# Reordering of the tensor engine's first-phase loop: scores, turns, embeddings, patch transposes and warm-up matmuls

A Trainium2 kernel in raw Bass, reviewed for correctness before it was run.

## The reference

~~~python
import numpy as np
import jax
import jax.numpy as jnp
def _softmax(x, axis=-1):
    return jax.nn.softmax(x, axis=axis)
def _gelu(x):
    return jax.nn.gelu(x, approximate=True)
def _silu(x):
    return jax.nn.silu(x)
def _sigmoid(x):
    return jax.nn.sigmoid(x)
def _layernorm(x, axis=-1, eps=1e-05):
    m = jnp.mean(x, axis=axis, keepdims=True)
    v = jnp.var(x, axis=axis, keepdims=True)
    return (x - m) / jnp.sqrt(v + eps)
def _scatter_add(tgt, idx, src, axis=0):
    return tgt.at[idx].add(src)
def _segment_sum(src, seg, n):
    return jax.ops.segment_sum(src, seg, n)
kernel_name = 'mk_audio_tower_d1_tok_audfeat512_r4_bc9121'
def setup_inputs(seed: int=0):
    np.random.seed(seed)
    _w = jnp.asarray
    def _rec_inputs():
        import jax
        import jax.numpy as jnp
        _rk = jax.random.key(seed)
        x = 7.22013e-05 + 1.00017 * jax.random.normal(jax.random.fold_in(_rk, 1), (64, 375, 8), jnp.float32)
        return x
    x = _rec_inputs()
    def _L0_tok_setup():
        import jax, jax.numpy as jnp
        import numpy as np
        PATCH_LENGTH = 16
        STRIDE = 8
        D_MODEL = 128
        N_FEATURES = 8
        key = jax.random.key(seed)
        kx, kw, kb = jax.random.split(key, 3)
        x = jax.random.normal(kx, (64, 1024, N_FEATURES), dtype=jnp.float32)
        in_dim = PATCH_LENGTH * N_FEATURES
        bound = 1.0 / np.sqrt(in_dim)
        W = jax.random.uniform(kw, (in_dim, D_MODEL), dtype=jnp.float32, minval=-bound, maxval=bound)
        b = jax.random.uniform(kb, (D_MODEL,), dtype=jnp.float32, minval=-bound, maxval=bound)
        return {'x': x, 'W': W, 'b': b}
    _L0_tok_all = _L0_tok_setup()
    _L0_tok_in = {k: v for k, v in _L0_tok_all.items() if k in ('W', 'b')}
    del _L0_tok_all
    def _L0_attn_setup():
        import jax, jax.numpy as jnp
        import numpy as np
        HEADS = 8
        DIM = 128
        DH = DIM // HEADS
        M = DIM // 2
        PINV_ITERS = 6
        KER = 33
        EPS_LN = 1e-05
        def _moore_penrose_pinv(x, iters=PINV_ITERS):
            I = jnp.eye(x.shape[-1], dtype=x.dtype)
            denom = jnp.max(jnp.sum(jnp.abs(x), axis=-1)) * jnp.max(jnp.sum(jnp.abs(x), axis=-2))
            z = jnp.swapaxes(x, -1, -2) / denom
            for _ in range(iters):
                xz = x @ z
                z = 0.25 * z @ (13.0 * I - xz @ (15.0 * I - xz @ (7.0 * I - xz)))
            return z
        def _forward(x, gamma, beta, w_qkv, res_kernel, w_out, b_out):
            b, n, d = x.shape
            mu = jnp.mean(x, axis=-1, keepdims=True)
            var = jnp.var(x, axis=-1, keepdims=True)
            normed = (x - mu) / jnp.sqrt(var + EPS_LN) * gamma + beta
            pad = -n % M
            xp = jnp.pad(normed, ((0, 0), (pad, 0), (0, 0)))
            N = n + pad
            qkv = xp @ w_qkv
            q, k, v = jnp.split(qkv, 3, axis=-1)
            to_heads = lambda t: t.reshape(b, N, HEADS, DH).transpose(0, 2, 1, 3)
            q = to_heads(q) * DH ** (-0.5)
            k = to_heads(k)
            v = to_heads(v)
            l = N // M
            q_l = q.reshape(b, HEADS, M, l, DH).mean(axis=3)
            k_l = k.reshape(b, HEADS, M, l, DH).mean(axis=3)
            attn1 = jax.nn.softmax(jnp.einsum('bhnd,bhmd->bhnm', q, k_l), axis=-1)
            attn2 = jax.nn.softmax(jnp.einsum('bhmd,bhld->bhml', q_l, k_l), axis=-1)
            attn3 = jax.nn.softmax(jnp.einsum('bhmd,bhnd->bhmn', q_l, k), axis=-1)
            out = attn1 @ (_moore_penrose_pinv(attn2) @ (attn3 @ v))
            conv = jax.lax.conv_general_dilated(v, res_kernel, window_strides=(1, 1), padding=((KER // 2, KER // 2), (0, 0)), feature_group_count=HEADS, dimension_numbers=('NCHW', 'OIHW', 'NCHW'))
            out = out + conv
            out = out.transpose(0, 2, 1, 3).reshape(b, N, HEADS * DH)
            out = out @ w_out + b_out
            out = out[:, -n:]
            return x + out
        key = jax.random.key(seed)
        ks = jax.random.split(key, 5)
        b, n, d = (4, 2048, DIM)
        inner = HEADS * DH
        x = jax.random.normal(ks[0], (b, n, d), jnp.float32)
        gamma = jnp.ones((d,), jnp.float32)
        beta = jnp.zeros((d,), jnp.float32)
        w_qkv = jax.random.normal(ks[1], (d, inner * 3), jnp.float32) * d ** (-0.5)
        res_kernel = jax.random.normal(ks[2], (HEADS, 1, KER, 1), jnp.float32) * 0.1
        w_out = jax.random.normal(ks[3], (inner, d), jnp.float32) * inner ** (-0.5)
        b_out = jnp.zeros((d,), jnp.float32)
        return dict(x=x, gamma=gamma, beta=beta, w_qkv=w_qkv, res_kernel=res_kernel, w_out=w_out, b_out=b_out)
    _L0_attn_all = _L0_attn_setup()
    _L0_attn_in = {k: v for k, v in _L0_attn_all.items() if k in ('gamma', 'beta', 'w_qkv', 'res_kernel', 'w_out', 'b_out')}
    del _L0_attn_all
    def _L0_ffn_setup():
        import jax, jax.numpy as jnp
        import numpy as np
        B, S, H, E, K = (8, 1024, 128, 8, 2)
        key = jax.random.key(seed)
        ks = jax.random.split(key, 7)
        s_h = 1.0 / np.sqrt(H)
        s_2h = 1.0 / np.sqrt(2 * H)
        return {'x': jax.random.normal(ks[0], (B, S, H), dtype=jnp.float32), 'gate_w': jax.random.uniform(ks[1], (H, E), minval=-s_h, maxval=s_h, dtype=jnp.float32), 'gate_b': jax.random.uniform(ks[2], (E,), minval=-s_h, maxval=s_h, dtype=jnp.float32), 'w1': jax.random.uniform(ks[3], (E, H, 2 * H), minval=-s_h, maxval=s_h, dtype=jnp.float32), 'b1': jax.random.uniform(ks[4], (E, 2 * H), minval=-s_h, maxval=s_h, dtype=jnp.float32), 'w2': jax.random.uniform(ks[5], (E, 2 * H, H), minval=-s_2h, maxval=s_2h, dtype=jnp.float32), 'b2': jax.random.uniform(ks[6], (E, H), minval=-s_2h, maxval=s_2h, dtype=jnp.float32)}
    _L0_ffn_all = _L0_ffn_setup()
    _L0_ffn_in = {k: v for k, v in _L0_ffn_all.items() if k in ('gate_w', 'gate_b', 'w1', 'b1', 'w2', 'b2')}
    del _L0_ffn_all
    return {'x': x, 'L0_tok_W': _L0_tok_in['W'], 'L0_tok_b': _L0_tok_in['b'], 'L0_attn_gamma': _L0_attn_in['gamma'], 'L0_attn_beta': _L0_attn_in['beta'], 'L0_attn_w_qkv': _L0_attn_in['w_qkv'], 'L0_attn_res_kernel': _L0_attn_in['res_kernel'], 'L0_attn_w_out': _L0_attn_in['w_out'], 'L0_attn_b_out': _L0_attn_in['b_out'], 'L0_ffn_gate_w': _L0_ffn_in['gate_w'], 'L0_ffn_gate_b': _L0_ffn_in['gate_b'], 'L0_ffn_w1': _L0_ffn_in['w1'], 'L0_ffn_b1': _L0_ffn_in['b1'], 'L0_ffn_w2': _L0_ffn_in['w2'], 'L0_ffn_b2': _L0_ffn_in['b2']}
def reference(x, L0_tok_W, L0_tok_b, L0_attn_gamma, L0_attn_beta, L0_attn_w_qkv, L0_attn_res_kernel, L0_attn_w_out, L0_attn_b_out, L0_ffn_gate_w, L0_ffn_gate_b, L0_ffn_w1, L0_ffn_b1, L0_ffn_w2, L0_ffn_b2):
    import jax
    import jax.numpy as jnp
    def _L0_tok_ref(x, W, b):
        import jax, jax.numpy as jnp
        import numpy as np
        PATCH_LENGTH = 16
        STRIDE = 8
        D_MODEL = 128
        N_FEATURES = 8
        B, L, C = x.shape
        n_patches = (L - PATCH_LENGTH) // STRIDE + 1
        starts = jnp.arange(n_patches) * STRIDE
        idx = starts[:, None] + jnp.arange(PATCH_LENGTH)[None, :]
        patches = x[:, idx, :]
        patches = patches.reshape(B, n_patches, PATCH_LENGTH * C)
        out = jnp.einsum('bnk,kd->bnd', patches, W) + b
        return out
    def _L0_attn_ref(x, gamma, beta, w_qkv, res_kernel, w_out, b_out):
        import jax, jax.numpy as jnp
        import numpy as np
        HEADS = 8
        DIM = 128
        DH = DIM // HEADS
        M = DIM // 2
        PINV_ITERS = 6
        KER = 33
        EPS_LN = 1e-05
        def _moore_penrose_pinv(x, iters=PINV_ITERS):
            I = jnp.eye(x.shape[-1], dtype=x.dtype)
            denom = jnp.max(jnp.sum(jnp.abs(x), axis=-1)) * jnp.max(jnp.sum(jnp.abs(x), axis=-2))
            z = jnp.swapaxes(x, -1, -2) / denom
            for _ in range(iters):
                xz = x @ z
                z = 0.25 * z @ (13.0 * I - xz @ (15.0 * I - xz @ (7.0 * I - xz)))
            return z
        def _forward(x, gamma, beta, w_qkv, res_kernel, w_out, b_out):
            b, n, d = x.shape
            mu = jnp.mean(x, axis=-1, keepdims=True)
            var = jnp.var(x, axis=-1, keepdims=True)
            normed = (x - mu) / jnp.sqrt(var + EPS_LN) * gamma + beta
            pad = -n % M
            xp = jnp.pad(normed, ((0, 0), (pad, 0), (0, 0)))
            N = n + pad
            qkv = xp @ w_qkv
            q, k, v = jnp.split(qkv, 3, axis=-1)
            to_heads = lambda t: t.reshape(b, N, HEADS, DH).transpose(0, 2, 1, 3)
            q = to_heads(q) * DH ** (-0.5)
            k = to_heads(k)
            v = to_heads(v)
            l = N // M
            q_l = q.reshape(b, HEADS, M, l, DH).mean(axis=3)
            k_l = k.reshape(b, HEADS, M, l, DH).mean(axis=3)
            attn1 = jax.nn.softmax(jnp.einsum('bhnd,bhmd->bhnm', q, k_l), axis=-1)
            attn2 = jax.nn.softmax(jnp.einsum('bhmd,bhld->bhml', q_l, k_l), axis=-1)
            attn3 = jax.nn.softmax(jnp.einsum('bhmd,bhnd->bhmn', q_l, k), axis=-1)
            out = attn1 @ (_moore_penrose_pinv(attn2) @ (attn3 @ v))
            conv = jax.lax.conv_general_dilated(v, res_kernel, window_strides=(1, 1), padding=((KER // 2, KER // 2), (0, 0)), feature_group_count=HEADS, dimension_numbers=('NCHW', 'OIHW', 'NCHW'))
            out = out + conv
            out = out.transpose(0, 2, 1, 3).reshape(b, N, HEADS * DH)
            out = out @ w_out + b_out
            out = out[:, -n:]
            return x + out
        return _forward(x, gamma, beta, w_qkv, res_kernel, w_out, b_out)
    def _L0_ffn_ref(x, gate_w, gate_b, w1, b1, w2, b2):
        import jax, jax.numpy as jnp
        import numpy as np
        B, S, H, E, K = (8, 1024, 128, 8, 2)
        logits = jnp.einsum('bsh,he->bse', x, gate_w) + gate_b
        topk_vals, topk_idx = jax.lax.top_k(logits, K)
        topk_weights = jax.nn.softmax(topk_vals, axis=-1)
        mask = jax.nn.one_hot(topk_idx, E, dtype=topk_weights.dtype)
        weights = jnp.einsum('bske,bsk->bse', mask, topk_weights)
        h = jax.nn.relu(jnp.einsum('bsh,ehf->bsef', x, w1) + b1)
        expert_out = jnp.einsum('bsef,efh->bseh', h, w2) + b2
        return jnp.einsum('bseh,bse->bsh', expert_out, weights)
    h = _L0_tok_ref(x, L0_tok_W, L0_tok_b)
    h = h + _L0_attn_ref(_layernorm(h, axis=-1), L0_attn_gamma, L0_attn_beta, L0_attn_w_qkv, L0_attn_res_kernel, L0_attn_w_out, L0_attn_b_out)
    h = h + _L0_ffn_ref(_layernorm(h, axis=-1), L0_ffn_gate_w, L0_ffn_gate_b, L0_ffn_w1, L0_ffn_b1, L0_ffn_w2, L0_ffn_b2)
    return h
_drawn_inputs = setup_inputs
def setup_inputs(seed=0):
    import zlib
    import numpy as np
    out = dict(_drawn_inputs(seed))
    spreads = {'L0_attn_gamma': (1.0, 0.2), 'L0_attn_beta': (0.0, 0.1), 'L0_attn_b_out': (0.0, 0.1)}
    factors = {'L0_ffn_b1': 6.597, 'L0_ffn_b2': 3.63}
    for name, (base, spread) in spreads.items():
        noise = np.random.default_rng([zlib.crc32(name.encode()), seed]).standard_normal(out[name].shape)
        drawn = base * np.exp(spread * noise) if base else spread * noise
        out[name] = jnp.asarray(drawn.astype(out[name].dtype))
    for name, factor in factors.items():
        out[name] = (out[name] * factor).astype(out[name].dtype)
    return out
~~~

## The kernel before

This version passed the check below.

Parts that the change does not touch are left out, as marked.

~~~python
import concourse.bass as bass
from concourse import mybir
from contextlib import ExitStack
F32 = mybir.dt.float32
U32 = mybir.dt.uint32
ALU = mybir.AluOpType
ACT = mybir.ActivationFunctionType
AX = mybir.AxisListType
RMAX = bass.bass_isa.ReduceOp.max
B, L, C = 64, 375, 8
PATCH, STRIDE = 16, 8
D = PATCH * C
NP = (L - PATCH) // STRIDE + 1
HEADS, DH = 8, 16
M = D // 2
PAD = -NP % M
KER = 33
ITERS = 6
EXPERTS, HID = 8, 256
EPS = 1e-5
NS = NP + 1
HALF = 64
BB = 8
UN = BB // 2
BLOCKS = B // BB
TT = 120
TILES = BB * NP // TT
TN = NP // TILES
BT = TILES * TT
BTP = BT + 8
GR = 4
SL = 2 * UN
NY = NS + DH
NZ = NS + 1
BW = SL * NS
PADW = float(PAD) ** 0.5
RHO = 0.25 ** (1.0 / 3.0)
T_OUT = 0.6875 / RHO
T_IN = 0.84375 / T_OUT
W_IN = 3.5 * RHO / T_IN
WARM_A, WARM_B, WARM_C = 1, 5, 1
CUT = (0, 8, 16, 24, 32)
NG = 4
SLOTS = GR * SL
POINTS = 2 * ITERS
LEAD, TRAIL = (0, 1), (2, 3)
STEPS = BLOCKS * EXPERTS
IDLE = ITERS
BEGIN = ITERS
TAIL = BLOCKS * ITERS
LOOPED = TAIL - BEGIN
CN_ME, CN_MO, CN_ROW, CN_COL, CN_EPS, CN_EPS2, CN_IOTA, CN_W = 128, 129, 130, 131, 132, 133, 134, 144
def wait(eng, sem, value):
    if isinstance(value, int) and value <= 0:
        return
    eng.wait_ge(sem, value)
def wait_apart(eng, met, *waits):
    waits = [(s, v if isinstance(v, int) else eng.to_reg(v)) for s, v in waits]
    eng.wait_ge(*met)
    for s, v in waits:
        wait(eng, s, v)
class Steps:
# ... lines 63 to 66 left out
    def done(self, ins, apart=False):
        ins.then_inc(self.sem, 1)
        self.k += 1
        if apart:
            wait_apart(self.eng, self.met, (self.sem, self.base + self.k))
        else:
            self.eng.wait_ge(self.sem, self.base + self.k)
    def end(self):
        assert self.k == self.per, self.k
def tower(nc, x, tok_w, tok_b, gamma, beta, w_qkv, res_k, w_out, b_out, gate_w, gate_b, w1, b1, w2, b2,
          consts, scratch, out):
    ctx = ExitStack()
    with ctx:
        def sb(name, shape, dt=F32):
            return ctx.enter_context(nc.sbuf_tensor(name, shape, dt))
        def sem(name):
            return ctx.enter_context(nc.semaphore(name))
        bank = [ctx.enter_context(nc.psum_tensor(f"bank{i}", [128, 512], F32)) for i in range(8)]
# ... lines 85 to 124 left out
        E = [sb(f"E{i}", [128, SL, NS]) for i in range(2)]
        X = [sb(f"X{i}", [128, SL, HALF]) for i in range(2)]
        XT = [sb(f"XT{i}", [128, SL, NY + 1]) for i in range(2)]
# ... lines 128 to 140 left out
        P, Q, W, T, PF = part("P"), part("Q"), part("W"), part("T"), part("PF")
        gv = sb("gv", [128, SLOTS, DH])
        bv = sb("bv", [128, UN, D])
        O = sb("O", [128, UN, D])
        OT = sb("OT", [D, BTP])
# ... lines 146 to 195 left out
        N_WA, N_WC = 6, 6
        N_FIRST, N_INIT = 4, 10
# ... lines 198 to 205 left out
        def turned_of(blk):
            return blk - 1 if 0 <= blk - 1 < BLOCKS else None
        def expert_step(i):
            return i - BEGIN if IDLE <= i - BEGIN < IDLE + STEPS else None
        def real(q):
            return (q - IDLE) // EXPERTS, (q - IDLE) % EXPERTS
        PASSES = (BEGIN + IDLE + STEPS) // ITERS + 1
        def step_of(blk, j, g):
            t = blk * POINTS + j - (g in TRAIL)
            return (t // POINTS, t % POINTS // 2, t % 2) if 0 <= t < BLOCKS * POINTS else None
        def rows3(ap, blk, n):
            return ap[:, bass.ds(blk * n, n), :]
        @block.sync
        def _(sp):
# ... lines 220 to 249 left out
            for q in range(LOOPED):
                up_weights(q)
                if q < LOOPED - 1:
                    down_weights(q)
                if q - IDLE > EXPERTS and real(q)[1] == 1:
                    store(real(q)[0] - 1)
            for blk in range(real(LOOPED - 2)[0], BLOCKS):
# ... lines 257 to 259 left out
        def _(pool):
# ... lines 261 to 314 left out
            pool.dma_start(b2_sb[:, :], b2).then_inc(s_wc, 16)
            def body(blk, first=False, more=True):
                for g in range(GR):
                    i = blk * GR + g
                    scale_rows(blk, g)
                    if not (first and g == 0):
                        columns(i - 1, (g - 1) % 2)
                    values(blk, g)
                    if g == 0 and more:
                        roots(blk + 1)
                    if g == 2 and more:
                        residual(blk + 1)
            body(0, True)
            with pool.Fori(1, BLOCKS - 1) as blk:
                body(blk)
            body(BLOCKS - 1, more=False)
            columns(BLOCKS * GR - 1, (GR - 1) % 2)
            pool.wait_ge(s_den, 2)
# ... lines 333 to 351 left out
            for blk in range(BLOCKS + 2):
                for j in range(POINTS):
                    for g in range(NG):
                        step = step_of(blk, j, g)
                        if step and step[2] == 0:
                            linear_term(step[0], step[1], g)
                    for g in range(NG):
                        step = step_of(blk, j, g)
                        if step and step[1:] == (ITERS - 1, 0) and step[0] + 1 < BLOCKS:
                            next_p(step[0] + 1, g)
                    if j == 4 and turned_of(blk) is not None:
                        root2(turned_of(blk))
        @block.scalar
        def _(act):
# ... lines 366 to 372 left out
            act.dma_start(wout_sb[:, :], w_out).then_inc(s_wb, 16)
            def patches(blk):
                act.wait_ge(s_pt, blk + 1)
                wait(act, s_h, blk)
# ... lines 377 to 415 left out
            act.wait_ge(s_init, N_FIRST)
            patches(0)
            normed(0)
            queries_keys(0)
            values(0)
            patches(1)
            exps(0, 0)
            def body(blk, first=False, more=True, ahead=True):
                for g in range(GR):
                    i, late = blk * GR + g, not (first and g == 0)
                    if more and g == 3:
                        queries_keys(blk + 1)
                    if not (first and g < 2):
                        gram_out(i - 2)
                    if late:
                        xt_out(i - 1, (g - 1) % 2)
                    if more and g == 2:
                        normed(blk + 1)
                    if more and g == 3:
                        values(blk + 1)
                    if more or g < 3:
                        exps(i + 1, (g + 1) % 2)
                    if ahead and g == 3:
                        patches(blk + 2)
            body(0, True)
            with act.Fori(1, BLOCKS - 2) as blk:
                body(blk)
            body(BLOCKS - 2, ahead=False)
            body(BLOCKS - 1, more=False, ahead=False)
            last = BLOCKS * GR - 1
            gram_out(last - 1)
# ... lines 447 to 456 left out
            def scaled(blk, k, g):
                n = blk * ITERS + k
                if k == 0:
                    act.wait_ge(s_p0[g], blk + 1)
                else:
                    act.wait_ge(s_p[g], n)
                wait(act, s_t[g], n)
# ... lines 464 to 487 left out
            def relus(q):
                e = real(q)[1]
                b = (q - LOOPED + 1) % 2 if q >= LOOPED else 0
                for f in range(2):
                    act.wait_ge(s_up, 2 * q + f + 1)
                    act.wait_ge(s_dn, q if q > LOOPED else q + 1)
                    act.activation(hT[:, b, f, 0:BT], bank[5 + f][:, 0:BT], ACT.Relu,
                                   bias=b1_sb[:, 2 * e + f:2 * e + f + 1]).then_inc(s_hT, 1)
# ... lines 496 to 502 left out
            for blk in range(PASSES):
                c = turned_of(blk)
                for j in range(POINTS):
                    if c is not None and j == 6 and blk < BLOCKS:
                        xn_here(c)
                    for n, g in enumerate((0, 2, 1, 3)):
                        step = step_of(blk, j + 1, g)
                        if step and step[2] == 0:
                            scaled(step[0], step[1], g)
                        i = blk * ITERS + j // 2
                        if n == 1 and expert_step(i) is not None and j % 2 == (i < TAIL):
                            relus(expert_step(i))
                    if c is not None:
                        if j == 2:
                            attention_rows(c)
                        elif j == 6:
                            if blk == BLOCKS:
                                xn_here(c)
                            xn_out(c)
                        elif j == 8:
                            gate_exp(c)
                        elif j == 10:
                            turned_weights(c)
                    if blk < BLOCKS and j == 9:
                        values_out(blk)
        @block.vector
        def _(dve):
# ... lines 530 to 575 left out
            def subtract(i, b):
                S = bank[4 + b][:, 0:BW].rearrange("p (s n) -> p s n", s=SL)
# ... lines 578 to 584 left out
            def normalise(i, b):
# ... lines 586 to 593 left out
                a2.end()
            def body(blk, first=False, more=True):
                for g in range(GR):
                    i = blk * GR + g
                    normalise(i, g % 2)
                    if more or g < 3:
                        subtract(i + 1, (g + 1) % 2)
                    if more and g == 0:
                        embed(blk + 1)
                    if more and g == 1:
                        norms(blk + 1)
            embed(0)
# ... lines 606 to 608 left out
            with dve.Fori(1, BLOCKS - 1) as blk:
                body(blk)
            body(BLOCKS - 1, more=False)
            dve.wait_ge(s_cs, BLOCKS * GR)
            dve.reduce_max(cmax[:, :], colsum[:, :], AX.X).then_inc(s_dmax, 1)
# ... lines 614 to 635 left out
            def second_half(blk, k, g):
                n = blk * ITERS + k
                dve.wait_ge(s_t[g], n + 1)
                dve.wait_ge(s_ww[g], n + 1)
                if k == ITERS - 1:
                    wait(dve, s_r, 2 * blk - (g in LEAD))
                dve.scalar_tensor_tensor(out=(P if k < ITERS - 1 else PF)[g], in0=T[g], scalar=T_OUT, in1=squared(g),
                                         op0=ALU.mult, op1=ALU.subtract).then_inc(s_p[g], 1)
            def h1(blk):
                dve.wait_ge(s_pr, blk + 1)
                r = resid[:, blk * TILES:(blk + 1) * TILES, :]
                dve.tensor_tensor(out=r, in0=bank[4][0:TT, 0:TILES * D].rearrange("p (t d) -> p t d", t=TILES),
                                  in1=r, op=ALU.add).then_inc(s_h1, 1)
            c1 = Steps(dve, s_d3, 1, (s_cn, 16))
            c2 = Steps(dve, s_d4, 8, (s_cn, 16))
            def third_stats(blk):
                c1.start(blk)
                r = resid[:, blk * TILES:(blk + 1) * TILES, :]
                dve.wait_ge(s_h1, blk + 1)
                ln_stats(lambda t: r[:, t, :], stats2, mv2, c1).then_inc(s_mv2, 1)
            def third_norm(blk):
                r = resid[:, blk * TILES:(blk + 1) * TILES, :]
                dve.wait_ge(s_rstd2, blk + 1)
                wait(dve, s_xnt, blk)
                ln_apply(xn, lambda t: r[:, t, :], mv2, rstd2).then_inc(s_xn, 1)
                c1.end()
            def every(ap, n):
                return ap.unsqueeze(2).broadcast_to([TT, TILES, n])
            def gate(blk):
                c2.start(blk)
                dve.wait_ge(s_gt, blk + 1)
                c2.done(dve.tensor_tensor(
                    out=lg[:, :, :], in0=bank[4][0:TT, 0:TILES * EXPERTS].rearrange("p (t e) -> p t e", t=TILES),
                    in1=gb_sb[0:TT, :].unsqueeze(1).broadcast_to([TT, TILES, EXPERTS]), op=ALU.add), True)
                for t in range(TILES):
                    ins = dve.max(top[:, t, :], lg[:, t, :])
                c2.done(ins)
                dve.tensor_tensor(out=dl[:, :, :], in0=lg[:, :, :], in1=every(top[:, :, 0], EXPERTS),
                                  op=ALU.subtract).then_inc(s_dl, 1)
                for t in range(TILES):
                    ins = dve.max_index(topi[:, t, :], top[:, t, :], lg[:, t, :])
                c2.done(ins)
            def gate_rest(blk):
                c2.done(dve.tensor_copy(topf[:, :, :], topi[:, :, :]))
                places = cn[0:TT, CN_IOTA:CN_IOTA + EXPERTS].unsqueeze(1).broadcast_to([TT, TILES, EXPERTS])
                dve.tensor_tensor(out=oh1[:, :, :], in0=places, in1=every(topf[:, :, 0], EXPERTS), op=ALU.is_equal)
                c2.done(dve.tensor_tensor(out=oh2[:, :, :], in0=places, in1=every(topf[:, :, 1], EXPERTS),
                                          op=ALU.is_equal))
                c2.done(dve.tensor_tensor(out=oh1[:, :, :], in0=oh1[:, :, :], in1=oh2[:, :, :], op=ALU.add))
                dve.wait_ge(s_exg, blk + 1)
                c2.done(dve.tensor_tensor(out=em[:, :, :], in0=ex[:, :, :], in1=oh1[:, :, :], op=ALU.mult))
                dve.reduce_sum(es[:, :], em[:, :, :], AX.X).then_inc(s_es, 1)
                dve.wait_ge(s_es, blk + 1)
                c2.done(dve.reciprocal(er[:, :], es[:, :]))
                c2.end()
            def gate_weights(blk):
                dve.tensor_tensor(out=wt[:, blk * TILES:(blk + 1) * TILES, :], in0=em[:, :, :],
                                  in1=every(er[:, :], EXPERTS), op=ALU.mult).then_inc(s_wt, 1)
                wait(dve, s_wtt, blk)
                dve.tensor_tensor(out=wtF[:, :, :], in0=em[:, :, :], in1=every(er[:, :], EXPERTS),
                                  op=ALU.mult).then_inc(s_wtF, 1)
            def attention_out(blk):
                dve.wait_ge(s_r, 2 * blk + 2)
                dve.tensor_scalar(O[:, :, :].rearrange("p u (g x) -> p g u x", g=GR),
                                  bank[4][:, :].rearrange("p (g u x) -> p g u x", g=GR, u=UN),
                                  1.0 / RHO, None, ALU.mult).then_inc(s_o, 1)
            def add_bias(blk):
                dve.wait_ge(s_b2, blk + 1)
                r = resid[:, blk * TILES:(blk + 1) * TILES, :]
                dve.wait_ge(s_h1, blk + 1)
                dve.tensor_tensor(out=r, in0=bank[4][0:TT, 0:TILES * D].rearrange("p (t d) -> p t d", t=TILES),
                                  in1=r, op=ALU.add).then_inc(s_acc, 1)
            def mix(q):
                blk, e = real(q)
                dve.wait_ge(s_dn, q + 2)
                before = acc
                if e == 0:
                    dve.wait_ge(s_wt, blk + 1)
                    dve.wait_ge(s_acc, blk + 1)
                    dve.wait_ge(s_mix, q + 2)
                    before = resid[:, blk * TILES:(blk + 1) * TILES, :]
                else:
                    dve.wait_ge(s_mix, q + 2)
                dst = acc
                if e == EXPERTS - 1:
                    dst = outb
                    wait(dve, s_out, 16 * TILES * blk)
                y = bank[7][0:TT, 0:TILES * D].rearrange("p (t d) -> p t d", t=TILES)
                for t in range(TILES):
                    ins = dve.scalar_tensor_tensor(out=dst[:, t, :], in0=y[:, t, :], scalar=wt[:, blk * TILES + t, e:e + 1],
                                                   in1=before[:, t, :], op0=ALU.mult, op1=ALU.add)
                ins.then_inc(s_mix, 1)
            for blk in range(PASSES):
                c = turned_of(blk)
                for j in range(POINTS):
                    for g in (0, 2, 1, 3):
                        step = step_of(blk, j, g)
                        if step:
                            (second_half if step[2] else first_half)(step[0], step[1], g)
                    i = blk * ITERS + j // 2
                    if expert_step(i - 1) is not None and j % 2 == (i >= TAIL):
                        mix(expert_step(i - 1))
                    if c is not None:
                        if j == 1:
                            attention_out(c)
                        elif j == 3:
                            h1(c)
                            third_stats(c)
                        elif j == 5:
                            third_norm(c)
                        elif j == 8:
                            gate(c)
                        elif j == 9:
                            gate_rest(c)
                            gate_weights(c)
                        elif j == 11:
                            add_bias(c)
        @block.tensor
        def _(pe):
            def mm(out, lhsT, rhs, start=True, stop=True):
                return pe.matmul(out, lhsT, rhs, start=start, stop=stop, skip_group_check=True)
            met = (s_cn, 16)
            pe.wait_ge(s_psum, 8)
            pe.wait_ge(s_init, N_FIRST)
            pe.wait_ge(s_cn, 16)
            def patches(blk):
                pe.wait_ge(s_pat, 16 * TILES * blk + 16 * TILES)
                wait(pe, s_vals, blk)
                for t in range(TILES):
                    ins = pe.transpose(bank[0][:, t * TT:(t + 1) * TT], pat[:, t, :], ident[0:TT, 0:TT])
                ins.then_inc(s_pt, 1)
            def embed(blk):
                pe.wait_ge(s_patT, blk + 1)
                wait(pe, s_h0, blk)
                for t in range(TILES):
                    ins = mm(bank[2][:, t * D:(t + 1) * D], patT[:, t * TT:t * TT + 128], tokw_sb[:, :])
                ins.then_inc(s_h, 1)
            def normed(blk):
                pe.wait_ge(s_nm, blk + 1)
                for t in range(TILES):
                    ins = pe.transpose(bank[0][:, t * TT:(t + 1) * TT], nm[:, t, :], ident[0:TT, 0:TT])
                ins.then_inc(s_nt, 1)
            def qkv(blk):
                pe.wait_ge(s_normT, blk + 1)
                rhs = normT[:, :, 0:NS]
                mm(bank[2][:, 0:BW].rearrange("p (b n) -> p b n", b=BB), wqkv_sb[:, 0:D], rhs).then_inc(s_q, 1)
                mm(bank[3][:, 0:BW].rearrange("p (b n) -> p b n", b=BB), wqkv_sb[:, D:2 * D], rhs).then_inc(s_k, 1)
                for u in range(UN):
                    ins = mm(bank[0][:, u * D:(u + 1) * D], normT[:, 2 * u:2 * u + 2, :].rearrange("p b n -> p (b n)"),
                             wqkv_sb[:, 2 * D:3 * D])
                ins.then_inc(s_v, 1)
            def scores(blk, g):
                i = blk * GR + g
                if g == 0:
                    pe.wait_ge(s_qk, 3 * blk + 3)
                wait(pe, s_sub, i - 1)
                r = slice(32 * g, 32 * g + 32)
                for b in range(BB):
                    for a, (lo, hi) in enumerate(halves):
                        ins = pe.matmul(bank[4 + g % 2][lo:hi, b * NS:(b + 1) * NS], qeo[r, b, a, :], kT[r, b, :],
                                        start=True, stop=True, skip_group_check=True, tile_position=(32 * g, lo))
                ins.then_inc(s_s, 1)
            def turn(i, b):
                pe.wait_ge(s_x, i + 1)
                wait(pe, s_xte, i)
                for u in range(UN):
                    ins = mm(bank[6][:, 2 * u * NZ:2 * (u + 1) * NZ],
                             X[b][:, 2 * u:2 * u + 2, :].rearrange("p b n -> p (b n)"), turner[:, :])
                ins.then_inc(s_xt, 1)
            def pair(out_bank, c, lhsT, rhs, **flags):
                n = rhs.shape[-1]
                for lo, hi in halves:
                    ins = mm(out_bank[lo:hi, c:c + n], lhsT[lo:hi, :], rhs[lo:hi, :], **flags)
                return ins
            def products(i, b):
                wait_apart(pe, met, (s_xte, i + 1), (s_vx, i + 1), (s_gram, 3 * i))
                for s in range(SL):
                    c = slice(s // 2 * NY, s // 2 * NY + NY)
                    for a, (lo, hi) in enumerate(halves):
                        to = halves[1 - a] if s % 2 else halves[a]
                        ins = mm((bank[1] if s % 2 else bank[7])[to[0]:to[1], c], XT[b][lo:hi, s, DH:NY],
                                 XT[b][lo:hi, s, 0:NY])
                    if s >= SL - 2:
                        ins.then_inc(s_g, 1)
            def keep_warm():
                for _ in range(WARM_A):
                    mm(bank[3][:, 0:3 * D], ident, wqkv_sb[:, :])
            pe.wait_ge(s_wa, 16 * N_WA)
            patches(0)
            embed(0)
            normed(0)
            qkv(0)
            pe.wait_ge(s_turner, 5)
            scores(0, 0)
            patches(1)
            def body(blk, first=False, more=True, ahead=True):
                for g in range(GR):
                    i, late = blk * GR + g, not (first and g == 0)
                    if late:
                        turn(i - 1, (g - 1) % 2)
                    if g < 3:
                        scores(blk, g + 1)
                    elif more:
                        scores(blk + 1, 0)
                    if more and g == 0:
                        embed(blk + 1)
                    if more and g == 2:
                        normed(blk + 1)
                    if late:
                        products(i - 1, (g - 1) % 2)
                    if more and g == 2:
                        qkv(blk + 1)
                    if ahead and g == 3:
                        patches(blk + 2)
                    if g != 2:
                        keep_warm()
            body(0, True)
            with pe.Fori(1, BLOCKS - 2) as blk:
                body(blk)
            body(BLOCKS - 2, ahead=False)
            body(BLOCKS - 1, more=False, ahead=False)
            last = BLOCKS * GR - 1
            turn(last, last % 2)
            products(last, last % 2)
            pe.wait_ge(s_wc, 16 * N_WC)
            pe.wait_ge(s_wb, 16)
            pe.transpose(bank[6][:, 0:2 * EXPERTS], b1_rows[:, :], ident[0:16, 0:16]).then_inc(s_b1t, 1)
            for _ in range(WARM_B):
                mm(bank[5][:, :], ident, w1_sb[:, 0:2, :].rearrange("p e f -> p (e f)"))
            def squares(first, second):
                last = {}
                for s in range(SL):
                    c = slice(s * NS, (s + 1) * NS)
                    for g, t, crossed in first + second:
                        for a, (lo, hi) in enumerate(halves):
                            to = halves[1 - a if crossed else a]
                            last[g] = mm(bank[g][to[0]:to[1], c], t[g][lo:hi, s, :], t[g][lo:hi, s, :])
                for g, t, crossed in first:
                    last[g].then_inc(s_pp[g], 1)
                for g, t, crossed in second:
                    last[g].then_inc(s_ww[g], 1)
            def p_ready(i, blk, g):
                wait_apart(pe, met, (s_p[g], i), (s_p0[g], blk + 1))
            def w_ready(n, g):
                wait_apart(pe, met, (s_w[g], n))
            def even(i, blk, lead=True, trail=True):
                for a, b in zip(LEAD, TRAIL):
                    if lead:
                        p_ready(i, blk, a)
                    if trail:
                        w_ready(i, b)
                    squares([(a, P, True)] * lead, [(b, W, False)] * trail)
            def odd(i, blk):
                for a, b in zip(LEAD, TRAIL):
                    w_ready(i + 1, a)
                    p_ready(i, blk, b)
                    squares([(b, P, True)], [(a, W, False)])
            def turn_out(blk):
                wait_apart(pe, met, (s_o, blk + 1))
                for u in range(UN):
                    ins = pe.transpose(bank[4][:, u * 128:(u + 1) * 128], O[:, u, :], ident)
                ins.then_inc(s_ot, 1)
            def project(blk):
                wait_apart(pe, met, (s_OT, blk + 1))
                for t in range(TILES):
                    ins = mm(bank[4][:, t * D:(t + 1) * D], OT[:, t * TT:t * TT + 128], wout_sb[:, :])
                ins.then_inc(s_pr, 1)
            def third_norm(blk):
                wait_apart(pe, met, (s_xn, blk + 1))
                for t in range(TILES):
                    ins = pe.transpose(bank[4][:, t * TT:(t + 1) * TT], xn[:, t, :], ident[0:TT, 0:TT])
                ins.then_inc(s_xnt, 1)
            def gate(blk):
                wait_apart(pe, met, (s_xnF, blk + 1))
                for t in range(TILES):
                    ins = mm(bank[4][:, t * EXPERTS:(t + 1) * EXPERTS], xnF[:, t * TT:t * TT + 128], gw_sb[:, :])
                ins.then_inc(s_gt, 1)
            def results(blk, part):
                if part == 0:
                    wait_apart(pe, met, (s_acc, blk), (s_gv, 2 * blk + 2))
                for g in (LEAD, TRAIL)[part]:
                    wait_apart(pe, met, (s_p[g], ITERS * blk + ITERS))
                    for s in range(SL):
                        j = g * SL + s
                        pair(bank[4], j * DH, PF[g][:, s, :], gv[:, j, :], start=(j == 0), stop=False)
                    for lo, hi in halves:
                        for a in range(2):
                            h = 2 * g + a
                            dst = bank[4][lo:hi, g * SL * DH:(g + 1) * SL * DH].rearrange("p (u a n) -> p u a n", u=UN, a=2)
                            ins = mm(dst[:, :, a, :], bands[lo:hi, h, :],
                                     bv[lo:hi, :, h * DH:(h + 1) * DH], start=False, stop=True)
                ins.then_inc(s_r, 1)
            pe.wait_ge(s_bands, 2)
            pe.wait_ge(s_init, N_INIT)
            pe.wait_ge(s_vals, BLOCKS)
            pe.wait_ge(s_qk, 3 * BLOCKS)
            pe.wait_ge(s_gram, 3 * BLOCKS * GR)
            def up(q, d, w, *ready):
                wait_apart(pe, met, (s_xnT, d + 1), *ready)
                for f in range(2):
                    wait_apart(pe, met, (s_hT, 2 * q + f + 1))
                    mm(bank[5 + f][:, 0:BT], w[:, f * 128:(f + 1) * 128],
                       xnT[:, bass.ds(d % BLOCKS * BT, BT)]).then_inc(s_up, 1)
            def up_here(q):
                up(q, (q + EXPERTS - IDLE) >> 3, w1c, (s_wup, 16 * q + 16))
            def up_there(q):
                d, e = real(q)
                up(q, d + 1, w1_sb[:, e, :])
            def weights(blk):
                wait_apart(pe, met, (s_wtF, blk + 1))
                for t in range(TILES):
                    ins = pe.transpose(bank[4][0:EXPERTS, t * TT:(t + 1) * TT], wtF[:, t, :], ident[0:TT, 0:TT])
                ins.then_inc(s_wtt, 1)
            def second_bias(blk):
                wait_apart(pe, met, (s_wT, blk + 1))
                for t in range(TILES):
                    ins = mm(bank[4][:, t * D:(t + 1) * D], wT[:, t * TT:t * TT + 128], b2_sb[:, :])
                ins.then_inc(s_b2, 1)
            def down(p, b, w, *ready):
                wait_apart(pe, met, (s_hT, 2 * p + 2), (s_mix, p + 1), *ready)
                for t in range(TILES):
                    for f in range(2):
                        ins = mm(bank[7][:, t * D:(t + 1) * D], hT[:, b, f, t * TT:t * TT + 128],
                                 w[:, f, :], start=(f == 0), stop=(f == 1))
                ins.then_inc(s_dn, 1)
            def down_here(p):
                down(p, 0, w2c, (s_wdn, 16 * p + 16))
            def down_there(q):
                e = real(q)[1]
                down(q + 1, (q - LOOPED + 1) % 2 if q >= LOOPED else 0, w2_sb[:, 2 * e:2 * e + 2, :])
            def warm():
                for _ in range(WARM_C):
                    mm(bank[5][:, :], ident, w1_sb[:, 0:2, :].rearrange("p e f -> p (e f)"))
            def pieces(c, k, j):
                if k == 0:
                    results(c, j)
                elif k == 1:
                    (project if j else turn_out)(c)
                elif k == 3:
                    (gate if j else third_norm)(c)
                elif k == 5:
                    (second_bias if j else weights)(c)
            def chosen(c, k, j):
                with pe.If_eq(pe.to_reg(k & 1), 1):
                    r = pe.to_reg(k)
                    for n in (1, 3, 5):
                        with pe.If_eq(r, n):
                            pieces(c, n, j)
            even(0, 0, trail=False)
            warm()
            odd(0, 0)
            warm()
            with pe.Fori(1, ITERS) as k:
                even(k, 0)
                warm()
                odd(k, 0)
                warm()
            with pe.Fori(1, BLOCKS) as blk:
                i = blk * ITERS
                even(i, blk)
                down_here(i - BEGIN)
                pieces(blk - 1, 0, 0)
                odd(i, blk)
                up_here(i - BEGIN)
                pieces(blk - 1, 0, 1)
                with pe.Fori(1, ITERS) as k:
                    i = blk * ITERS + k
                    even(i, blk)
                    down_here(i - BEGIN)
                    chosen(blk - 1, k, 0)
                    odd(i, blk)
                    up_here(i - BEGIN)
                    chosen(blk - 1, k, 1)
            even(BLOCKS * ITERS, BLOCKS, lead=False)
            for i in range(TAIL, BEGIN + IDLE + STEPS + 1):
                c, k = turned_of(i // ITERS), i % ITERS
                if expert_step(i) is not None:
                    up_there(expert_step(i))
                if c is not None:
                    pieces(c, k, 0)
                down_there(expert_step(i - 1))
                if c is not None:
                    pieces(c, k, 1)
_INS = ['x', 'L0_tok_W', 'L0_tok_b', 'L0_attn_gamma', 'L0_attn_beta', 'L0_attn_w_qkv', 'L0_attn_res_kernel',
        'L0_attn_w_out', 'L0_attn_b_out', 'L0_ffn_gate_w', 'L0_ffn_gate_b', 'L0_ffn_w1', 'L0_ffn_b1',
        'L0_ffn_w2', 'L0_ffn_b2']
def shape_constants():
    import numpy as np
    cn = np.zeros((128, CN_W), np.float32)
    cn[:, 0:128] = np.eye(128)
    p = np.arange(128)
    cn[:, CN_ME] = np.where(p // DH % 2 == 0, DH ** -0.5, 0.0)
    cn[:, CN_MO] = np.where(p // DH % 2 == 1, DH ** -0.5, 0.0)
    cn[:, CN_ROW] = np.where(p % HALF == 0, PADW, 1.0)
    cn[:, CN_COL] = np.where(p % HALF == 0, 1.0 / PADW, np.where(p % HALF < NS, 1.0, 0.0))
    cn[:, CN_EPS] = EPS
    cn[:, CN_EPS2] = EPS ** 2
    cn[:, CN_IOTA:CN_IOTA + EXPERTS] = np.arange(EXPERTS)
    return cn
def kernel(**inputs):
    import numpy as _np
    import concourse.bacc as _bacc
    from concourse.bass_utils import run_bass_kernel_spmd as _run
    nc = _bacc.Bacc("TRN2", target_bir_lowering=False, num_devices=1)
    arrays, args = {}, []
    for name in _INS:
        a = _np.ascontiguousarray(inputs[name])
        arrays[f"in_{name}"] = a
        args.append(nc.dram_tensor(f"in_{name}", a.shape, F32, kind="ExternalInput").ap())
    arrays["in_consts"] = shape_constants()
    consts = nc.dram_tensor("in_consts", (128, CN_W), F32, kind="ExternalInput").ap()
    scratch = nc.dram_tensor("scratch", (HEADS, 2 * NP + 1), F32, kind="Internal").ap()
    out = nc.dram_tensor("out", (B, NP, D), F32, kind="ExternalOutput").ap()
# ... lines 1049 to 1052 left out
~~~

## The change

The change reorders the tensor engine's work inside each group of the attention phase. For g < 3, scores for the next group are issued ahead of the turn, so the vector and scalar engines get their input sooner. The block-level pieces (embed, normed, patches) fill the gap between a turn and its products while the scalar engine evacuates the turn. A warm-up matmul takes that gap only in groups that have no such piece, which keeps the array busy at less cost.

~~~diff
--- before.py
+++ after.py
@@ -830,26 +830,26 @@
             patches(1)
             def body(blk, first=False, more=True, ahead=True):
                 for g in range(GR):
                     i, late = blk * GR + g, not (first and g == 0)
+                    if g < 3:
+                        scores(blk, g + 1)
                     if late:
                         turn(i - 1, (g - 1) % 2)
-                    if g < 3:
-                        scores(blk, g + 1)
-                    elif more:
-                        scores(blk + 1, 0)
                     if more and g == 0:
                         embed(blk + 1)
-                    if more and g == 2:
+                    elif more and g == 2:
                         normed(blk + 1)
+                    elif ahead and g == 3:
+                        patches(blk + 2)
+                    else:
+                        keep_warm()
+                    if g == 3 and more:
+                        scores(blk + 1, 0)
                     if late:
                         products(i - 1, (g - 1) % 2)
                     if more and g == 2:
                         qkv(blk + 1)
-                    if ahead and g == 3:
-                        patches(blk + 2)
-                    if g != 2:
-                        keep_warm()
             body(0, True)
             with pe.Fori(1, BLOCKS - 2) as blk:
                 body(blk)
             body(BLOCKS - 2, ahead=False)
~~~

## The check

The check is the build for the chip, then a run in the instruction-level simulator with its race detector on. The run must end, and the outputs must be finite and agree with the reference within bounds. The ways it can end:

A. it passes
B. a data race: two accesses to the same memory (SBUF, PSUM or DRAM) that nothing orders, a PSUM bank conflict among them
C. a semaphore race: a wait that different increments can meet, or an increment or clear that is not ordered with a wait and can change what the wait sees
D. deadlock or hang: instructions wait on each other for ever, whether the build finds the cycle, the simulator stops, or the run times out
E. NaN or inf turns up in an output or on the way
F. wrong values: finite, but they differ from the reference by more than the check allows
G. a read of memory that was never written or still holds another tile's data, or an access out of bounds
H. the build refuses the kernel: no space, an operand or instruction that the hardware rules do not allow, or a check of the builder such as low-precision accumulation
I. the chip stops the program with an error

## The review, before the run

Sizes used: `BLOCKS` = 8, `GR` = 4, `NS` = 46, `BW` = 368. The bodies run as block 0, blocks 1–5 in `Fori(1, BLOCKS - 2)`, block 6 with `ahead=False`, and block 7 with `more=False, ahead=False`.

**Bank 3, `keep_warm` against the keys (least trust).** `qkv(blk)` puts the keys in `bank[3][:, 0:BW]` and raises `s_k`. `keep_warm` overwrites `bank[3][:, 0:3 * D]`, columns 0–383, which covers all 368 key columns. The scalar engine drains the keys in `queries_keys(blk + 1)`, the first item of its group 3. The tensor engine learns that the drain is over in `scores`, through `pe.wait_ge(s_qk, 3 * blk + 3)` at g == 0.

In the old order `keep_warm` at group 3 stood after `scores(blk + 1, 0)`, so that wait covered it. The new warm-up sits in the `else` of the chain, ahead of `if g == 3 and more: scores(blk + 1, 0)`. Who reaches it:
- Blocks 0–5: g=0 embed, g=1 warm, g=2 normed, g=3 patches. Only g=1 warms, after this block's `scores(blk, 0)` and before the next `qkv`. Safe.
- Block 7: every group warms, but `scores(7, 0)` already waited for `s_qk` 24 and no further `qkv` exists. Safe.
- Block 6, g=3: `ahead` is False, so the `else` runs. The tensor order is `qkv(7)` at the end of g=2, then `turn(26, 0)`, `keep_warm()`, and only then `scores(7, 0)` with its wait for 24.

`turn(26)` is the only possible barrier. It waits for `s_x` ≥ 27 and `s_xte` ≥ 26. Group 26's exponentials are issued by the scalar engine in group 1 of block 6, and `xt_out(25)` in group 2. `queries_keys(7)` comes later, at the head of group 3. Neither wait implies that bank 3 was read. `s_k` orders only the key matmul before the read; it says nothing about the overwrite that follows.

So a tensor write and a scalar read of the same PSUM bytes are unordered. On silicon the Trainium skill's page "PSUM — Partial Sum Buffer" treats such same-bank, same-quadrant overlap as a collision. If the write lands first, block 7's keys become rows of `wqkv_sb`, which would also be a wrong value. The race detector should speak before the comparison does.

**Patches before scores, bank 0.** `patches(blk + 2)` waits for `s_vals` ≥ blk+2, apparently raised by the scalar `values(blk + 1)`. That follows `queries_keys(blk + 1)`, `gram_out(i - 2)` and `xt_out(i - 1)`. Their tensor inputs are `qkv(blk + 1)` and `products(i - 2)` from g=2, and `turn(i - 1)`, which still precedes patches. No cycle appears. The scalar `exps(i + 1)`, which needs the delayed scores, comes after `values`. The hidden bodies leave a small doubt.

**Scores before turn.** `scores(blk, g + 1)` waits for `s_sub` ≥ i, meaning `subtract(i - 1)`, issued by the vector engine in the step of group i−2. That does not need `turn(i - 1)`. Banks 4/5 and 6 are separate. No deadlock and no new overlap.

**Bank 2.** `embed(blk + 1)` still follows `scores(blk, 0)`, so the queries in bank 2 have been drained. Safe.

**Products and bank 6.** `products` still follows `turn(i - 1)` and waits for `s_xte`, `s_vx` and `s_gram`. Banks 1 and 7 keep their guards. Safe.

**Counts.** Each real piece runs as many times as before, so every semaphore keeps its total. `keep_warm` carries no increment. Block 0 still skips turn and products at g=0.

**Shapes, dtypes, numerics.** No operand changes. Warm-up results are never meant to be read.

Chances: A 3%, B 88%, C 1%, D 3%, E 0.5%, F 3%, G 0.5%, H 0.5%, I 0.5%.

Forecast: B

## The result

The version failed with a data race.

~~~text
PsumBankConflict: PSUM bank conflict (core 0): Activation READ(bank3) and the earlier PE WRITE(bank3) both use PSUM bank 3, partitions 0-31, and nothing orders them: the earlier instruction is PE instruction #1100 and engine Activation is only synchronized with PE instructions through #1091. Two engines may not access one 2048-byte PSUM bank within the same 32-partition quadrant at the same time, reads included and whether or not their bytes overlap (here partitions 0-127 on PE and 0-127 on Activation): the bank is one single-ported RAM per partition and the hardware does not arbitrate. On trn2 the NEFF runs to completion and NRT reports TRAINIUM_NC_ERROR_TYPE_PSUM_COLLISION (NRT_EXEC_COMPLETED_WITH_ERR, code 1004), a colliding read can return corrupted data and a colliding Activation or DVE write is mostly dropped; measured for every pairing of a PE write, an Activation read or write and a DVE read or write in one block, clean across quadrants and across banks. Order the two with a semaphore wait, or put them on different banks. (neuron-cc's scheduler fences such pairs, in a pass concourse does not run; Tile serializes the accesses to each PSUM bank.)
Prior Instruction I-5844 :  PE Matmult out=[dt.float32@bank3_set:[[512, 128], [1, 384]]] in=[dt.float32@wqkv_sb_set:[[384, 128], [1, 384]], dt.float32@cn_set:[[144, 128], [1, 128]]] start_tensor_calc=True stop_tensor_calc=True tile_size=(128, 128) tile_position=(0, 0) 
Current Instruction I-1707 : ACT Activation wait:S[s_k]>=8 out=[dt.float32@kT_set:[[368, 128], [1, 368]]] in=[dt.float32@bank3_set:[[512, 128], [1, 368]], 0, 1, 0] func=ActivationFunctionType.Copy  update:S[s_qk]++1
~~~

## The repair

A later version passed the same check. Against the failing version:

~~~diff
--- before.py
+++ after.py
@@ -835,19 +835,19 @@
                         scores(blk, g + 1)
                     if late:
                         turn(i - 1, (g - 1) % 2)
                     if more and g == 0:
                         embed(blk + 1)
                     elif more and g == 2:
                         normed(blk + 1)
                     elif ahead and g == 3:
                         patches(blk + 2)
-                    else:
+                    elif g != 3 or not more:
                         keep_warm()
                     if g == 3 and more:
                         scores(blk + 1, 0)
                     if late:
                         products(i - 1, (g - 1) % 2)
                     if more and g == 2:
                         qkv(blk + 1)
             body(0, True)
             with pe.Fori(1, BLOCKS - 2) as blk:
~~~

## Why

The fault is the place of `keep_warm()` in the new chain of `body`. It is the last `else` after `embed`, `normed` and `patches`, and that chain now stands before `if g == 3 and more: scores(blk + 1, 0)`.

`keep_warm` writes `bank[3][:, 0:3 * D]`, which is columns 0–383 on all 128 partitions. `qkv` leaves the next block's keys in `bank[3][:, 0:BW]`, columns 0–367, and raises `s_k`. The scalar engine copies them to `kT`. The wait that tells the tensor engine that the query and key copies are finished is `pe.wait_ge(s_qk, 3 * blk + 3)`, inside `scores` at g == 0.

In the old order group 3 issued `scores(blk + 1, 0)` and only later `keep_warm()`, so the wait covered the warm-up. In the new order one trip reaches the `else` before that wait. It is `body(BLOCKS - 2, ahead=False)`, block 6, at g=3. There `more` is true, `ahead` is false and g is neither 0 nor 2. Blocks 0–5 take `patches(blk + 2)` at g=3 instead.

The tensor engine's order there is `qkv(7)` at the end of g=2, `turn(26, 0)`, `keep_warm()`, then `scores(7, 0)`. `turn(26, 0)` waits for `s_x` at 27 and `s_xte` at 26. `s_xte` at 26 follows from `xt_out(25)`, which the scalar engine issues in group 2 of block 6. The exponentials of group 26 are issued in its group 1. Both precede `queries_keys(7)`, so neither wait implies that the key copy has run. The lines that raise these two semaphores are not printed, but the run bears this out: the tool message gives the PE write as the earlier instruction.

The tool message agrees. The reader waits for `S[s_k]>=8`, the value raised by `qkv(7)`, writes `kT_set` and adds 1 to `s_qk`. The writer is a matmul of `cn_set` (`ident`) with `wqkv_sb_set`, 384 columns into `bank3_set`, which is `keep_warm`'s operand list.

The instruction numbers fit too, if waits carry no number of their own. With the key matmul at #1091, four value matmuls take #1092–#1095, the four matmuls of `turn` take #1096–#1099, and the warm-up is #1100. The scalar engine is ordered after #1091 by `s_k` and after nothing later.

The repair is the single line `elif g != 3 or not more:` in place of `else:`. It changes only block 6 at g=3, where no warm-up is now issued. The first write to bank 3 after `qkv(7)` is then the warm-up of block 7 at g=0, which follows `scores(7, 0)` and its wait for `s_qk` at 24. The conflicting write is gone, so this cures the fault and does not merely silence the detector. The price is one warm-up matmul.

The repaired version, which passed, keeps the other moves: `scores(blk, g + 1)` before `turn`, and `patches` before `scores(blk + 1, 0)`. Neither is a fault in itself. Moving that one warm-up behind `scores(blk + 1, 0)` should also work by the same ordering (not run).

The evidence does not settle what values the failing version would have produced, because the run stopped at the conflict.

## On a chip

It can do harm on a chip: the Trainium skill's page "PSUM — Partial Sum Buffer" reports that a TensorE write meeting a ScalarE read in one bank and quadrant raises `PSUM_COLLISION`, and the read mostly returns wrong data. If the warm-up finishes before the copy starts, the code itself shows that block 7's keys have been replaced by rows of `wqkv_sb`, with no collision needed. How often either happens depends on timing that nothing above measures.

## The review in hindsight

The review named the fault, the trip and the letter. The deciding step was to run the new chain for every combination of `more` and `ahead` and to find "Block 6, g=3: `ahead` is False, so the `else` runs". It then tested the one candidate barrier, `turn(26, 0)`, against the scalar engine's program order, and found that both of its waits can be met before `queries_keys(7)`. The tool message names the same pair of accesses.

The bank 3 list has one small gap. It covers blocks 0–5, block 7, and block 6 at g=3, but not the warm-up of block 6 at g=1. That one is safe because `scores(6, 0)` had already waited for `s_qk` at 21 and `qkv(7)` comes later. The omission did not affect the forecast.

## What to carry to other kernels

A dummy matmul is still a real write to its bank, so when it moves, find the wait that used to stand between it and the last reader of that bank. When a chain of flags chooses what fills a slot, run it for each peeled call such as `ahead=False`, because the fallback branch may be reached only in one boundary trip. A wait on some other semaphore of the reading engine helps only if, in that engine's program order, the increment comes with or after the read in question; even then, check that the increment cannot fire before the read completes.
